# A change to a kernel

A Trainium2 kernel in raw Bass. Each change is traced through the code before it is run; then its result is given, and at the end why.

## The inputs

From the reference program:

~~~python
kernel_name = 'mk_gnn_resnorm_d4_gnn_r64_20ba9a'
~~~

The reference program's inputs, by name, type and shape:

~~~text
x: float32 [50000, 128]
src: int32 [25000]
dst: int32 [25000]
edge_attr_50: float32 [25000, 50]
edge_weight: float32 [25000]
L0_gnn_W_pre: float32 [128, 128]
L0_gnn_b_pre: float32 [128]
L0_gnn_W1: float32 [128, 128]
L0_gnn_b1: float32 [128]
L0_gnn_W2: float32 [128, 128]
L0_gnn_b2: float32 [128]
L0_gnn_gamma: float32 [128]
L0_gnn_beta: float32 [128]
L1_gnn_W: float32 [128, 128]
L1_gnn_b: float32 [128]
L1_gnn_gamma: float32 [128]
L1_gnn_beta: float32 [128]
L2_gnn_W_n2m: float32 [128, 64]
L2_gnn_W_edge: float32 [50, 64]
L2_gnn_W_q: float32 [64, 64]
L2_gnn_b_q: float32 [64]
L2_gnn_W_k: float32 [64, 64]
L2_gnn_b_k: float32 [64]
L2_gnn_W_v: float32 [64, 64]
L2_gnn_b_v: float32 [64]
L2_gnn_W_e: float32 [64, 64]
L2_gnn_W_skip: float32 [64, 64]
L2_gnn_b_skip: float32 [64]
L2_gnn_W_beta: float32 [192, 1]
L2_gnn_W_m2n: float32 [64, 128]
L3_gnn_W1: float32 [128, 128]
L3_gnn_b1: float32 [128]
L3_gnn_W2: float32 [128, 128]
L3_gnn_b2: float32 [128]
~~~

## The kernel

This version passes the check below. Parts that the changes do not touch are left out, as marked.

~~~python
from contextlib import ExitStack
import concourse.bass as bass
from concourse import mybir
from concourse.alu_op_type import AluOpType as ALU
F32, BF16, I32 = mybir.dt.float32, mybir.dt.bfloat16, mybir.dt.int32
ACT = mybir.ActivationFunctionType
P = 128
N, E, D = 50000, 25000, 128
R, M, H = 50, 64, 4
C = M // H
EPS = 1e-5
G = 8
NB = -(-N // (P * G))
# ... lines 14 to 23 left out
W = T * P
EROW = 256
ER = EPAD // EROW
# ... lines 27 to 31 left out
    def slot(self, m):
        return self.c % m
# ... lines 34 to 49 left out
def after(eng, sem, b, lag=0, per=1, n=None):
    value = per * (b.n + 1 - lag)
    if isinstance(value, int):
        if value <= 0:
            return
        value = value if n is None else min(value, per * n)
    eng.wait_ge(sem, value)
def landed(eng, sems, b, per):
    eng.wait_ge(sems[b.slot(len(sems))], per * (b.turn(len(sems)) + 1))
def freed(eng, sems, b, per):
    value = per * b.turn(len(sems))
    if not (isinstance(value, int) and value == 0):
        eng.wait_ge(sems[b.slot(len(sems))], value)
# ... lines 63 to 65 left out
class Steps:
    def __init__(self, eng, sem, per):
        self.eng, self.sem, self.per = eng, sem, per
    def start(self, batch):
        self.batch, self.k = batch, 0
    def made(self, instruction):
        instruction.then_inc(self.sem, 1)
        self.k += 1
        self.eng.wait_ge(self.sem, self.batch * self.per + self.k)
    def end(self):
        assert self.k == self.per, (self.k, self.per)
def pass_semaphores(nc, ctx, prefix):
    made = []
    def sem(name):
        made.append(nc.alloc_semaphore(prefix + name))
        return made[-1]
# ... lines 82 to 86 left out
def carry(eng, sem):
    eng.sem_inc(sem, 1)
def over_tiles(row, tiles=G):
    return row.unsqueeze(1).broadcast_to([P, tiles, row.shape[-1]])
def over_width(cols, width=D):
    return cols.unsqueeze(2).broadcast_to([P, cols.shape[-1], width])
# ... lines 93 to 98 left out
        last = dve.bn_stats(stats[:, t, :], z[:, t, :])
# ... lines 100 to 104 left out
def prepare(nc, k, a):
    with ExitStack() as ctx:
        sb = lambda name, shape, dt=F32: ctx.enter_context(nc.sbuf_tensor(name, shape, dt))
        ps = lambda name, shape: ctx.enter_context(nc.psum_tensor(name, shape, F32))
        sem = pass_semaphores(nc, ctx, "")
# ... lines 110 to 116 left out
        part = sb("part", [ER, EROW], I32)
# ... lines 118 to 137 left out
        bank = [ps(f"turn_{i}", [P, 512]) for i in range(2)]
        mm = [ps(f"product_{i}", [P, 512]) for i in range(5)]
        block = ctx.enter_context(nc.Block())
        @block.sync
        def _(sp):
# ... lines 143 to 149 left out
            sp.dma_start(rows[:, 3, :], a["edge_weight"].rearrange("(r c) -> r c", c=EROW)).then_inc(idx_loaded, 16)
            sp.wait_ge(zero_made, 1)
            for s in range(0, NB, 7):
                sp.dma_start(k["agg"][s * P * G:(s + 7) * P * G, :].rearrange("(b p k) d -> p b (k d)", p=P, k=G),
                             k["zero"][:].unsqueeze(1).broadcast_to([P, 7, G * D])).then_inc(k["agg_zeroed"], 16)
            sp.wait_ge(rows_made, 1)
            sp.dma_start(k["keep_dram"].rearrange("(r c) -> r c", c=EROW), keep_r[:]).then_inc(keep_stored, 16)
            sp.wait_ge(keep_stored, 16)
            sp.dma_start(k["keep"][:], k["keep_dram"].partition_broadcast(P)).then_inc(keep_loaded, 16)
            sp.wait_ge(keep_loaded, 16)
            for s in range(0, NB, 7):
# ... lines 161 to 167 stand in the diff
        columns = [(k["b_pre_c"], a["L0_gnn_b_pre"]), (k["b1_c"], a["L0_gnn_b1"]), (k["gamma1_c"], a["L1_gnn_gamma"]),
                   (k["beta1_c"], a["L1_gnn_beta"]), (bskip_c, a["L2_gnn_b_skip"])]
        wide = [(k["b2_r"], a["L0_gnn_b2"]), (k["gamma0_r"], a["L0_gnn_gamma"]), (k["beta0_r"], a["L0_gnn_beta"]), (k["b_pre_r"], a["L0_gnn_b_pre"]),
                (k["b_l1_r"], a["L1_gnn_b"]), (k["b1_l3_r"], a["L3_gnn_b1"]), (k["b2_l3_r"], a["L3_gnn_b2"])]
        n_weights = len(weights) + len(columns) + 1 + 2
        @block.scalar
        def _(act):
            with nc.allow_non_contiguous_dma(reason="vectors of a few hundred bytes, once"):
                for tile, source in weights:
                    act.dma_start(tile if isinstance(tile, bass.AP) else tile[:], source).then_inc(w_loaded, 16)
                for tile, source in columns:
                    act.dma_start(tile[:], source.unsqueeze(1)).then_inc(w_loaded, 16)
# ... lines 180 to 183 left out
                for tile, source in wide:
                    act.dma_start(tile[:], source.partition_broadcast(P)).then_inc(wide_loaded, 16)
# ... lines 186 to 188 left out
        def _(pool):
            pool.memset(k["zero"][:], 0.0).then_inc(zero_made, 1)
            pool.memset(k["ident"][:], 0.0).then_inc(pool_steps, 1)
            pool.wait_ge(pool_steps, 1)
            pool.affine_select(out=k["ident"][:], in_=k["ident"][:], compare_op=ALU.not_equal, fill=1.0, base=0,
# ... lines 194 to 213 left out
        def bias_parts(dve, steps, out, row):
            w = row.shape[-1]
            steps.made(dve.tensor_copy(bias_hi[:, 0:w], row))
            steps.made(dve.tensor_tensor(bias_a[:, 0:w], row, bias_hi[:, 0:w], ALU.subtract))
            steps.made(dve.tensor_copy(bias_mid[:, 0:w], bias_a[:, 0:w]))
            steps.made(dve.tensor_tensor(bias_a[:, 0:w], bias_a[:, 0:w], bias_mid[:, 0:w], ALU.subtract))
            steps.made(dve.tensor_scalar(bias_b[:, 0:w], bias_hi[:, 0:w], k["ident"][:, 0:1], None, ALU.mult))
            steps.made(dve.scalar_tensor_tensor(bias_b[:, 0:w], bias_mid[:, 0:w], k["ident"][:, 1:2], bias_b[:, 0:w], ALU.mult, ALU.add))
            steps.made(dve.scalar_tensor_tensor(out, over_tiles(bias_a[:, 0:w], 4), k["ident"][:, 2:3], over_tiles(bias_b[:, 0:w], 4),
                                                ALU.mult, ALU.add))
        tables = [k["src_lo"], k["src_hi"], k["src_c"], k["weight_c"], k["dst_lo"], k["dst_hi"], k["last_c"]]
        @block.vector
        def _(dve):
# ... lines 227 to 245 left out
            dve.scalar_tensor_tensor(rows[:, 6, :], rows[:, 6, :], FAR, dst_f[:, 1:EROW + 1], ALU.mult, ALU.add).then_inc(rows_made, 1)
# ... lines 247 to 278 left out
            dve.tensor_copy(k["w_r"][:], mm[3][:, 0:M + 1])
            dve.tensor_copy(k["b_r"][:], mm[4][:, 0:M + 1])
# ... lines 281 to 288 left out
        def _(pe):
# ... lines 290 to 302 left out
            pe.transpose(mm[2][0:M, 0:M], wskip[:], k["ident"][0:M, 0:M]).then_inc(mul_done, 1)
# ... lines 304 to 313 left out
            pe.matmul(mm[4][:, 256:256 + D], lhs[:, 0, :], k["w2"][:], start=True, stop=True).then_inc(mul_done, 1)
def scatter_rows(pool, table, rows, indices, landed):
    for t in range(T):
        pool.indirect_dma_start(table, bass.IndirectOffsetOnAxis(indices[:, t:t + 1], 0), rows[:, t, :], None,
                                bounds_check=NPAD - 1, oob_is_err=False).then_inc(landed, 16)
def gather_rows(pool, rows, table, indices, landed):
    for t in range(T):
        pool.indirect_dma_start(rows[:, t, :], None, table,
                                bass.IndirectOffsetOnAxis(indices[:, t:t + 1], 0)).then_inc(landed, 16)
def edges_layer0(nc, k, a):
    with ExitStack() as ctx:
        sb = lambda name, shape, dt=F32: ctx.enter_context(nc.sbuf_tensor(name, shape, dt))
        ps = lambda name, shape: ctx.enter_context(nc.psum_tensor(name, shape, F32))
        sem = pass_semaphores(nc, ctx, "")
        index_ready, sindex_ready, turned, xt_ready, h_done, h_ready = map(sem, ("e0_index", "e0_sindex", "e0_turned", "e0_xt", "e0_h_done", "e0_h"))
        summed, r_done, r_ready, out_done, out_ready = map(sem, ("e0_summed", "e0_r_done", "e0_r", "e0_out_done", "e0_out"))
        hot_ready, hot_used, out_steps, degree_steps, counted, const = map(sem, ("e0_hot", "e0_hot_used", "e0_out_steps", "e0_degree_steps", "e0_counted", "e0_const"))
# ... lines 331 to 333 left out
        issued = sem("issued")
        gi, si = sb("gi", [P, 2, T], I32), sb("si", [P, 2, T], I32)
        rows = sb("rows0", [P, 2, T, D])
        xt, hs, agg, r1, out = (sb(x, [P, 2, W]) for x in ("xt", "hs", "aggs", "r1", "e0_rows_out"))
# ... lines 338 to 341 left out
        p_t, p_h, p_r, p_o = (ps(x, [P, W]) for x in ("p_t", "p_h", "p_r", "p_o"))
        p_count = [ps("p_count_src", [P, 512]), ps("p_count_dst", [P, 512])]
        block = ctx.enter_context(nc.Block())
        DEPTH = 4
# ... lines 346 to 366 left out
        def _(pe):
# ... lines 368 to 370 left out
            def step(at):
                if b := at(3):
# ... lines 373 to 375 left out
                    pe.matmul(p_r[:], k["w1"][:], agg[:, s, :], start=True, stop=True).then_inc(r_done, 1)
# ... lines 377 to 390 left out
                if b := at(2):
# ... lines 392 to 394 left out
                    pe.matmul(p_h[:], k["w_pre"][:], xt[:, s, :], start=True, stop=True).then_inc(h_done, 1)
# ... lines 396 to 408 left out
        def _(act):
            def step(at):
                if b := at(2):
# ... lines 412 to 414 left out
                    act.activation(xt[:, s, :], p_t[:], ACT.Copy).then_inc(xt_ready, 1)
                if b := at(3):
# ... lines 417 to 419 left out
                    act.activation(r1[:, s, :], p_r[:], ACT.Relu, bias=k["b1_c"][:]).then_inc(r_ready, 1)
                if b := at(2):
# ... lines 422 to 424 left out
                    act.activation(hs[:, s, :], p_h[:], ACT.Identity, bias=k["b_pre_c"][:]).then_inc(h_ready, 1)
# ... lines 426 to 430 left out
        def _(dve):
            out_steps_ = Steps(dve, out_steps, 1)
            dve.wait_ge(const, 1)
            def step(at):
# ... lines 435 to 442 left out
                if b := at(2):
# ... lines 444 to 447 left out
                    dve.tensor_tensor_scan(agg[:, s, :], k["keep"][:, bass.ds(b.n * W, W)], hs[:, s, :],
                                           agg[:, 1 - s, W - 1:W], ALU.mult, ALU.add).then_inc(summed, 1)
                if b := at(3):
# ... lines 451 to 456 left out
                    dve.scalar_tensor_tensor(tiles(out[:, s, :]), tiles(out[:, s, :]), 0.0, over_tiles(k["none0_r"][:], T),
                                             ALU.max, ALU.subtract).then_inc(out_ready, 1)
# ... lines 459 to 469 left out
            dve.tensor_scalar(deg[:, 1, :], p_count[1][:, 0:COLS], 1.0, None, ALU.add).then_inc(deg_ready, 1)
# ... lines 471 to 474 left out
            dve.tensor_tensor(k["sum_w"][:], k["dinv_src"][:], k["valid"][:], ALU.mult).then_inc(degree_steps, 1)
            dve.wait_ge(degree_steps, 3)
            dve.tensor_tensor(k["square_w"][:], k["sum_w"][:], k["sum_w"][:], ALU.mult)
def edges_sum(nc, k, name, source, weighted):
    with ExitStack() as ctx:
        sb = lambda n, shape, dt=F32: ctx.enter_context(nc.sbuf_tensor(name + n, shape, dt))
        ps = lambda n, shape: ctx.enter_context(nc.psum_tensor(name + n, shape, F32))
        sem = pass_semaphores(nc, ctx, name)
# ... lines 483 to 486 left out
        issued = sem("issued")
        gi, si = sb("gi", [P, 2, T], I32), sb("si", [P, 2, T], I32)
        rows = sb("rows", [P, 2, T, D])
        agg, out = sb("sums", [P, 2, W]), sb("out", [P, 2, W])
        p_t, p_o = [ps(f"p_t{i}", [P, W]) for i in range(2)], [ps(f"p_o{i}", [P, W]) for i in range(2)]
        block = ctx.enter_context(nc.Block())
        DEPTH = 4
# ... lines 494 to 565 left out
def edges_attention(nc, k, a):
    with ExitStack() as ctx:
        sb = lambda n, shape, dt=F32: ctx.enter_context(nc.sbuf_tensor("at_" + n, shape, dt))
        ps = lambda n, shape: ctx.enter_context(nc.psum_tensor("at_" + n, shape, F32))
        sem = pass_semaphores(nc, ctx, "at_")
# ... lines 571 to 575 left out
        U = 4
# ... lines 577 to 579 left out
        issued = sem("issued")
        pe_issued = sem("pe_issued")
# ... lines 582 to 596 left out
        DEPTH = 6
# ... lines 598 to 696 left out
        def _(dve):
            dve.wait_ge(const, 4)
            highest, outs = Steps(dve, max_steps, 4), Steps(dve, out_steps, 1)
            def step(at):
# ... lines 701 to 730 left out
                if b := at(4):
# ... lines 732 to 736 left out
                    dve.tensor_tensor_scan(den[:, s, :], change[:, s, 0, :], change[:, s, 1, :],
                                           den[:, 1 - s, W - 1:W], ALU.mult, ALU.add).then_inc(den_summed, 1)
                    after(dve, weighted, b)
                    after(dve, summed, b, lag=1)
                    dve.tensor_tensor_scan(acc[:, s, :], p_d[0:M, :], v_w[:, s, :],
                                           acc[:, 1 - s, W - 1:W], ALU.mult, ALU.add).then_inc(summed, 1)
                if b := at(2):
# ... lines 744 to 747 left out
                    dve.scalar_tensor_tensor(product[:, s, :], p_q[:], k["b_q"][:], vk[:, b.slot(U), :], ALU.add, ALU.mult).then_inc(product_ready, 1)
            pipeline(dve, EB, U, DEPTH, step)
class NodeInput:
    def __init__(self, sem, n_tables, slots, reads_x=False):
        self.sems = [sem(f"loaded{i}") for i in range(slots)]
        self.per, self.reads_x = 16 * n_tables, reads_x
    def landed(self, eng, b):
        s, turn = b.slot(len(self.sems)), b.turn(len(self.sems))
        more = 16 if self.reads_x and b.is_last(NB) else 0
        eng.wait_ge(self.sems[s], self.per * (turn + 1) + more)
    def load(self, sp, tile, table, b, width=D):
        sem = self.sems[b.slot(len(self.sems))]
# ... lines 760 to 765 left out
def nodes_layer0(nc, k, a):
    with ExitStack() as ctx:
        sb = lambda n, shape, dt=F32: ctx.enter_context(nc.sbuf_tensor("n0_" + n, shape, dt))
        ps = lambda n, shape: ctx.enter_context(nc.psum_tensor("n0_" + n, shape, F32))
        sem = pass_semaphores(nc, ctx, "n0_")
        x_turned, xt_ready, h_done, var1, root1, scale1, norm1, beta_done, gamma_done, res_ready = map(
            sem, ("x_turned", "xt_ready", "h_done", "var1", "root1", "scale1", "norm1", "beta_done", "gamma_done", "res_ready"))
        var2, root2, scale2, x1_ready, x1_turned, x1t_ready, y_done, hs_ready, steps1, steps2, norm_steps1, norm_steps2 = map(
            sem, ("var2", "root2", "scale2", "x1_ready", "x1_turned", "x1t_ready", "y_done", "hs_ready", "steps1", "steps2", "norm_steps1", "norm_steps2"))
        U = 4
        source = NodeInput(sem, 2, U, reads_x=True)
        x1_stored, hs_stored = ([sem(f"{n}{i}") for i in range(2)] for n in ("x1_stored", "hs_stored"))
        x, agg, z = (sb(n, [P, U, G, D]) for n in ("x", "agg", "z"))
        xt, x1, x1t, hs = (sb(n, [P, 2, G, D]) for n in ("xt", "x1", "x1t", "hs"))
# ... lines 780 to 783 left out
        p_x, p_h, p_x1, p_y = (ps(n, [P, G, D]) for n in ("p_x", "p_h", "p_x1", "p_y"))
        block = ctx.enter_context(nc.Block())
        DEPTH = 6
# ... lines 787 to 805 left out
        def _(pool):
            def step(at):
                if b := at(2):
                    u = b.slot(U)
                    after(pool, x_turned, b)
                    pool.tensor_tensor(x[:, u], x[:, u], over_tiles(k["beta0_r"][:]), ALU.add).then_inc(beta_done, 1)
                    after(pool, norm1, b)
                    pool.tensor_tensor(z[:, u], z[:, u], over_tiles(k["gamma0_r"][:]), ALU.mult).then_inc(gamma_done, 1)
                    after(pool, beta_done, b)
                    after(pool, gamma_done, b)
                    pool.tensor_tensor(z[:, u], z[:, u], x[:, u], ALU.add).then_inc(res_ready, 1)
            pipeline(pool, NB, U, DEPTH, step)
        @block.tensor
        def _(pe):
            def step(at):
                if b := at(6):
                    after(pe, x1t_ready, b)
                    after(pe, hs_ready, b, lag=1)
                    for t in range(G):
                        last = pe.matmul(p_y[:, t, :], x1t[:, b.slot(2), t, :], k["w_l1"][:], start=t % 4 == 0, stop=False,
                                         skip_group_check=True)
                    for c in range(2):
                        last = pe.matmul(p_y[:, 4 * c:4 * c + 4, :], k["ones_b"][:], k["bias_l1"][:], start=False, stop=True,
                                         skip_group_check=True)
# ... lines 830 to 836 left out
                if b := at(0):
# ... lines 838 to 841 left out
                    last.then_inc(x_turned, 1)
                if b := at(1):
                    after(pe, xt_ready, b)
                    after(pe, norm1, b, lag=1)
                    for t in range(G):
                        pe.matmul(p_h[:, t, :], xt[:, b.slot(2), t, :], k["w_pre"][:], start=t % 4 == 0, stop=False,
                                  skip_group_check=True)
                    for c in range(2):
                        pe.matmul(p_h[:, 4 * c:4 * c + 4, :], k["ident"][:], agg[:, b.slot(U), 4 * c:4 * c + 4, :], start=False, stop=False,
                                  skip_group_check=True)
                        last = pe.matmul(p_h[:, 4 * c:4 * c + 4, :], k["ones_b"][:], k["bias_h"][:], start=False, stop=True,
                                         skip_group_check=True)
# ... lines 854 to 856 left out
        def _(act):
            def step(at):
# ... lines 859 to 865 left out
                if b := at(5):
                    after(act, x1_turned, b)
                    after(act, y_done, b, lag=2)
                    act.activation(x1t[:, b.slot(2)], p_x1[:], ACT.Copy).then_inc(x1t_ready, 1)
                if b := at(0):
                    after(act, x_turned, b)
                    after(act, h_done, b, lag=2)
                    act.activation(xt[:, b.slot(2)], p_x[:], ACT.Copy).then_inc(xt_ready, 1)
# ... lines 874 to 881 left out
                if b := at(3):
                    s = b.slot(2)
                    after(act, var2, b)
                    act.activation(r2[:, s], mv2[:, s, :, 1], ACT.Sqrt, bias=k["eps"][:]).then_inc(root2, 1)
                if b := at(1):
                    s = b.slot(2)
                    after(act, var1, b)
                    act.activation(r1[:, s], mv1[:, s, :, 1], ACT.Sqrt, bias=k["eps"][:]).then_inc(root1, 1)
            pipeline(act, NB, U, DEPTH, step)
        @block.vector
        def _(dve):
            first, second = Steps(dve, steps1, 3), Steps(dve, steps2, 3)
            norm_first, norm_second = Steps(dve, norm_steps1, 1), Steps(dve, norm_steps2, 1)
            def step(at):
                if b := at(2):
# ... lines 897 to 900 left out
                    dve.scalar_tensor_tensor(nm1[:, s], mv1[:, s, :, 0], -0.5, r1[:, s], ALU.mult, ALU.mult).then_inc(scale1, 1)
                if b := at(4):
# ... lines 903 to 906 left out
                    dve.scalar_tensor_tensor(nm2[:, s], mv2[:, s, :, 0], -0.5, r2[:, s], ALU.mult, ALU.mult).then_inc(scale2, 1)
                if b := at(6):
                    after(dve, y_done, b)
                    freed(dve, hs_stored, b, 16)
                    dve.tensor_tensor(hs[:, b.slot(2)], p_y[:], over_width(k["dinv_src"][:, bass.ds(b.n * G, G)]), ALU.mult).then_inc(hs_ready, 1)
# ... lines 912 to 922 left out
def nodes_batch_stats(nc, k, a):
    with ExitStack() as ctx:
        sb = lambda n, shape, dt=F32: ctx.enter_context(nc.sbuf_tensor("bs_" + n, shape, dt))
        ps = lambda n, shape: ctx.enter_context(nc.psum_tensor("bs_" + n, shape, F32))
        sem = pass_semaphores(nc, ctx, "bs_")
        sum_ready, square_ready, used, const, totals, steps_, root, rows_ready, rows_done = map(
            sem, ("sum", "square", "used", "const", "totals", "steps", "root", "rows_ready", "rows_done"))
        U = 4
        source = NodeInput(sem, 2, U)
        h, agg, sq = sb("h", [P, U, G, D]), sb("agg", [P, U, G, D]), sb("sq", [P, 2, G, D])
        zero = sb("zero", [P, P])
        mean, ex2, var, inv, scale, shift = (sb(n, [P, 1]) for n in ("mean", "ex2", "var", "inv", "scale", "shift"))
# ... lines 935 to 937 left out
        DEPTH = 1
# ... lines 939 to 973 left out
        def _(act):
# ... lines 975 to 981 left out
            act.activation(inv[:], var[:], ACT.Sqrt, bias=k["eps"][:]).then_inc(root, 1)
        @block.vector
        def _(dve):
            def step(at):
                if b := at(0):
                    u = b.slot(U)
                    source.landed(dve, b)
                    dve.tensor_tensor(h[:, u], h[:, u], agg[:, u], ALU.add).then_inc(sum_ready, 1)
# ... lines 990 to 997 left out
            dve.wait_ge(root, 1)
# ... lines 999 to 1008 left out
def nodes_layer1(nc, k, a):
    with ExitStack() as ctx:
        sb = lambda n, shape, dt=F32: ctx.enter_context(nc.sbuf_tensor("n1_" + n, shape, dt))
        sem = pass_semaphores(nc, ctx, "n1_")
        sum_ready, scaled, shifted, z_ready, var, root, scale_ready, x2_ready, steps_ = map(
            sem, ("sum", "scaled", "shifted", "z", "var", "root", "scale", "x2", "steps"))
        U = 4
        source = NodeInput(sem, 3, U)
# ... lines 1017 to 1019 left out
        diff = sb("diff", [P, G])
        stats, mv, r, nm = sb("stats", [P, G, 6]), sb("mv", [P, 2, G, 2]), sb("r", [P, 2, G]), sb("nm", [P, 2, G])
        block = ctx.enter_context(nc.Block())
        DEPTH = 2
# ... lines 1024 to 1038 left out
        def _(pool):
            def step(at):
                if b := at(1):
                    u = b.slot(U)
                    after(pool, scaled, b)
                    pool.tensor_tensor(h[:, u], h[:, u], over_tiles(k["bn_shift_r"][:]), ALU.add).then_inc(shifted, 1)
                if b := at(0):
                    u = b.slot(U)
                    source.landed(pool, b)
                    pool.tensor_tensor(h[:, u], h[:, u], agg[:, u], ALU.add).then_inc(sum_ready, 1)
            pipeline(pool, NB, U, DEPTH, step)
        @block.scalar
        def _(act):
            def step(at):
                if b := at(2):
                    s = b.slot(2)
                    after(act, var, b)
                    act.activation(r[:, s], mv[:, s, :, 1], ACT.Sqrt, bias=k["eps"][:]).then_inc(root, 1)
                    after(act, scale_ready, b)
                    freed(act, x2_stored, b, 16)
                    for t in range(G):
                        last = act.activation(x2[:, s, t, :], h[:, b.slot(U), t, :], ACT.Identity, scale=r[:, s, t:t + 1], bias=nm[:, s, t:t + 1])
# ... lines 1061 to 1063 left out
        def _(dve):
            steps = Steps(dve, steps_, 4)
            def step(at):
                if b := at(2):
# ... lines 1068 to 1070 left out
                    dve.scalar_tensor_tensor(h[:, u], h[:, u], 0.0, x[:, u], ALU.max, ALU.add).then_inc(z_ready, 1)
                    after(dve, z_ready, b)
                    node_stats(dve, steps, h[:, u], stats, mv[:, s], diff[:]).then_inc(var, 1)
                if b := at(1):
                    u = b.slot(U)
                    after(dve, sum_ready, b)
                    for t in range(G):
                        last = dve.scalar_tensor_tensor(h[:, u, t, :], h[:, u, t, :], k["dinv_src"][:, bass.ds(b.n * G + t, 1)], k["bn_scale_r"][:],
                                                        ALU.mult, ALU.mult)
                    last.then_inc(scaled, 1)
                if b := at(2):
                    s = b.slot(2)
                    after(dve, root, b)
                    steps.made(dve.reciprocal(r[:, s], r[:, s]))
                    dve.scalar_tensor_tensor(nm[:, s], mv[:, s, :, 0], -0.5, r[:, s], ALU.mult, ALU.mult).then_inc(scale_ready, 1)
                    steps.end()
            pipeline(dve, NB, U, DEPTH, step)
def nodes_layer2(nc, k, a):
    with ExitStack() as ctx:
# ... lines 1090 to 1117 stand in the diff
                if b := at(0):
                    u = b.slot(U)
# ... lines 1120 to 1129 stand in the diff
            all_landed(sp, x3_stored, NB, 16)
            all_landed(sp, hs_stored, NB, 16)
        @block.gpsimd
        def _(pool):
# ... lines 1134 to 1151 stand in the diff
                    after(pool, gate_in, b, lag=2)
                    pool.tensor_tensor(prod[:, s], msg[:, u], over_tiles(k["w_out"][:]), ALU.mult).then_inc(gated, 1)
            pipeline(pool, NB, U, DEPTH, step)
# ... lines 1155 to 1252 stand in the diff
                    dve.tensor_tensor(z[:, s], p_y[:], x[:, u], ALU.add).then_inc(z_ready, 1)
                    after(dve, z_ready, b)
# ... lines 1255 to 1272 stand in the diff
        sb = lambda n, shape, dt=F32: ctx.enter_context(nc.sbuf_tensor("n3_" + n, shape, dt))
        ps = lambda n, shape: ctx.enter_context(nc.psum_tensor("n3_" + n, shape, F32))
        sem = pass_semaphores(nc, ctx, "n3_")
        sum_ready, scaled, g_ready, turned, gt_ready, y_done, y_ready = map(sem, ("sum", "scaled", "g", "turned", "gt", "y_done", "y"))
        U = 4
        source = NodeInput(sem, 2, U)
        stored = [sem(f"stored{i}") for i in range(2)]
        h, agg = sb("h", [P, U, G, D]), sb("agg", [P, U, G, D])
        gt, y = sb("gt", [P, 2, G, D]), sb("y", [P, 2, G, D])
        p_t, p_y = [ps(f"p_t{i}", [P, G, D]) for i in range(2)], [ps(f"p_y{i}", [P, G, D]) for i in range(2)]
        block = ctx.enter_context(nc.Block())
        DEPTH = 3
        @block.sync
        def _(sp):
            def step(at):
                if b := at(0):
                    u = b.slot(U)
                    after(sp, turned, b, lag=U)
                    source.load(sp, h[:, u], k["hs3"], b)
                    source.load(sp, agg[:, u], k["agg"], b)
# ... lines 1293 to 1298 left out
        def _(pool):
            def step(at):
                if b := at(0):
                    u = b.slot(U)
                    source.landed(pool, b)
                    pool.tensor_tensor(h[:, u], h[:, u], agg[:, u], ALU.add).then_inc(sum_ready, 1)
            pipeline(pool, NB, U, DEPTH, step)
        @block.tensor
        def _(pe):
            def step(at):
                if b := at(3):
# ... lines 1310 to 1312 left out
                    for t in range(G):
                        last = pe.matmul(p_y[s][:, t, :], gt[:, s, t, :], k["w2_l3"][:], start=True, stop=True)
                    last.then_inc(y_done, 1)
                if b := at(2):
# ... lines 1317 to 1319 left out
                    for t in range(G):
                        last = pe.transpose(p_t[s][:, t, :], h[:, b.slot(U), t, :], k["ident"][:])
# ... lines 1322 to 1324 left out
        def _(act):
            def step(at):
                if b := at(3):
# ... lines 1328 to 1330 left out
                    act.activation(y[:, s], p_y[s][:], ACT.Copy).then_inc(y_ready, 1)
                if b := at(2):
# ... lines 1333 to 1335 left out
                    act.activation(gt[:, s], p_t[s][:], ACT.Copy).then_inc(gt_ready, 1)
            pipeline(act, NB, U, DEPTH, step)
        @block.vector
        def _(dve):
            def step(at):
                if b := at(1):
# ... lines 1342 to 1348 left out
                    dve.scalar_tensor_tensor(h[:, u], h[:, u], 0.0, over_width(k["dinv_dst"][:, bass.ds(b.n * G, G)]), ALU.max, ALU.mult).then_inc(g_ready, 1)
            pipeline(dve, NB, U, DEPTH, step)
def nodes_layer3_out(nc, k, a):
    with ExitStack() as ctx:
        sb = lambda n, shape, dt=F32: ctx.enter_context(nc.sbuf_tensor("n4_" + n, shape, dt))
        sem = pass_semaphores(nc, ctx, "n4_")
        sum_ready, scaled, z_ready, var, root, scale_ready, out_ready, steps_ = map(
            sem, ("sum", "scaled", "z", "var", "root", "scale", "out", "steps"))
        U = 4
        source = NodeInput(sem, 3, U)
# ... lines 1359 to 1361 left out
        diff = sb("diff", [P, G])
        stats, mv, r, nm = sb("stats", [P, G, 6]), sb("mv", [P, 2, G, 2]), sb("r", [P, 2, G]), sb("nm", [P, 2, G])
        block = ctx.enter_context(nc.Block())
        DEPTH = 2
# ... lines 1366 to 1387 left out
        def _(pool):
            def step(at):
                if b := at(0):
                    u = b.slot(U)
                    source.landed(pool, b)
                    pool.tensor_tensor(h[:, u], h[:, u], agg[:, u], ALU.add).then_inc(sum_ready, 1)
            pipeline(pool, NB, U, DEPTH, step)
        @block.scalar
        def _(act):
            def step(at):
                if b := at(2):
                    s = b.slot(2)
                    after(act, var, b)
                    act.activation(r[:, s], mv[:, s, :, 1], ACT.Sqrt, bias=k["eps"][:]).then_inc(root, 1)
                    after(act, scale_ready, b)
                    freed(act, stored, b, 16)
                    for t in range(G):
                        last = act.activation(out[:, s, t, :], h[:, b.slot(U), t, :], ACT.Identity, scale=r[:, s, t:t + 1], bias=nm[:, s, t:t + 1])
# ... lines 1406 to 1408 left out
        def _(dve):
            steps = Steps(dve, steps_, 5)
            def step(at):
                if b := at(2):
# ... lines 1413 to 1415 left out
                    steps.made(dve.tensor_tensor(h[:, u], h[:, u], x[:, u], ALU.add))
                    node_stats(dve, steps, h[:, u], stats, mv[:, s], diff[:]).then_inc(var, 1)
                if b := at(1):
                    u = b.slot(U)
                    after(dve, sum_ready, b)
                    for t in range(G):
                        last = dve.scalar_tensor_tensor(h[:, u, t, :], h[:, u, t, :], k["dinv_dst"][:, bass.ds(b.n * G + t, 1)], k["b2_l3_r"][:],
                                                        ALU.mult, ALU.add)
                    last.then_inc(scaled, 1)
                if b := at(2):
                    s = b.slot(2)
                    after(dve, root, b)
                    steps.made(dve.reciprocal(r[:, s], r[:, s]))
                    dve.scalar_tensor_tensor(nm[:, s], mv[:, s, :, 0], -0.5, r[:, s], ALU.mult, ALU.mult).then_inc(scale_ready, 1)
                    steps.end()
            pipeline(dve, NB, U, DEPTH, step)
def build(nc, a, passes=99):
    with ExitStack() as ctx:
        made = {}
        for name, shape, dt in (
                ("ident", [P, P], F32), ("zero", [P, G * D], F32), ("eps", [P, 1], F32), ("keep", [P, EPAD], BF16), ("count_iota", [P, COLS], F32),
                ("valid", [P, COLS], F32), ("dinv_src", [P, COLS], F32), ("dinv_dst", [P, COLS], F32),
                ("sum_w", [P, COLS], F32), ("square_w", [P, COLS], F32),
                ("src_lo", [P, ET], F32), ("src_hi", [P, ET], F32), ("src_c", [P, ET], F32), ("weight_c", [P, ET], F32),
# ... lines 1440 to 1446 stand in the diff
                ("b_pre_c", [P, 1], F32), ("b1_c", [P, 1], F32), ("gamma1_c", [P, 1], F32), ("beta1_c", [P, 1], F32),
                ("b2_r", [P, D], F32), ("none0_r", [P, D], F32), ("gamma0_r", [P, D], F32), ("beta0_r", [P, D], F32),
                ("b_pre_r", [P, D], F32), ("b_l1_r", [P, D], F32), ("b1_l3_r", [P, D], F32), ("b2_l3_r", [P, D], F32),
                ("ones_b", [P, P], BF16), ("bias_h", [P, 4, D], BF16), ("bias_l1", [P, 4, D], BF16), ("bias_r", [P, 4, M + 1], BF16),
                ("bn_scale_r", [P, D], F32), ("bn_shift_r", [P, D], F32)):
            made[name] = ctx.enter_context(nc.sbuf_tensor("k_" + name, shape, dt))
        for name, width in (("agg", D), ("agg_m", M), ("x1", D), ("hs1", D), ("x2", D), ("x3", D), ("hs3", D), ("hs4", D)):
            made[name] = nc.dram_tensor("t_" + name, [NPAD, width], F32).ap()
        k = made
        k["keep_dram"] = nc.dram_tensor("t_keep", [EPAD], BF16).ap()
# ... lines 1457 to 1501 left out
~~~

## The check

Each version is built for the chip and then run in the instruction-level simulator with its race detector on. The run must end, and the outputs must be finite and agree with the reference within bounds. A version can fail by a data race, a semaphore race, a deadlock, NaN or inf, wrong values, a read of memory that it has not written, or a refusal by the build. The simulator fills memory that was never written with NaN and refuses most reads of bytes that still belong to an earlier tile.

## Change 1, to the kernel above

~~~diff
--- before.py
+++ after.py
@@ -161,7 +161,7 @@
                 sp.dma_start(k["agg_m"][s * P * G:(s + 7) * P * G, :].rearrange("(b p k) d -> p b (k d)", p=P, k=G),
                              k["zero"][:, 0:G * M].unsqueeze(1).broadcast_to([P, 7, G * M])).then_inc(k["agg_m_zeroed"], 16)
         weights = [(k["w_pre"], a["L0_gnn_W_pre"]), (k["w1"], a["L0_gnn_W1"]), (k["w2"], a["L0_gnn_W2"]), (k["w_l1"], a["L1_gnn_W"]),
-                   (k["w_m2n"], a["L2_gnn_W_m2n"]), (k["w1_l3"], a["L3_gnn_W1"]), (k["w2_l3"], a["L3_gnn_W2"]),
+                   (k["w_m2n"][0:M, :], a["L2_gnn_W_m2n"]), (k["w_m2n"][M:2 * M, :], a["L2_gnn_W_m2n"]), (k["w1_l3"], a["L3_gnn_W1"]), (k["w2_l3"], a["L3_gnn_W2"]),
                    (wn2m, a["L2_gnn_W_n2m"]), (wedge, a["L2_gnn_W_edge"]), (we, a["L2_gnn_W_e"]), (wskip, a["L2_gnn_W_skip"]),
                    (wqkv[:, 0, :], a["L2_gnn_W_q"]), (wqkv[:, 1, :], a["L2_gnn_W_v"]), (wqkv[:, 2, :], a["L2_gnn_W_k"]),
                    (wbeta, a["L2_gnn_W_beta"].rearrange("(j m) o -> m (j o)", m=M))]
@@ -1090,28 +1090,28 @@
         sb = lambda n, shape, dt=F32: ctx.enter_context(nc.sbuf_tensor("n2_" + n, shape, dt))
         ps = lambda n, shape: ctx.enter_context(nc.psum_tensor("n2_" + n, shape, F32))
         sem = pass_semaphores(nc, ctx, "n2_")
-        x_turned, xt_ready, r_done, xr_ready, gated, gate_in, beta_ready, diff_ready, mix_ready = map(
-            sem, ("x_turned", "xt_ready", "r_done", "xr", "gated", "gate_in", "beta", "diff", "mix"))
+        x_turned, xt_ready, r_done, gated, gate_in, beta_ready, diff_ready, mix_ready = map(
+            sem, ("x_turned", "xt_ready", "r_done", "gated", "gate_in", "beta", "diff", "mix"))
         mix_turned, mixt_ready, m_done, z_ready, var, root, scale_ready, x3_ready = map(
             sem, ("mix_turned", "mixt", "m_done", "z", "var", "root", "scale", "x3"))
         x3_turned, x3t_ready, y_done, hs_ready, gate_steps, mix_steps, steps_, pool_steps = map(
             sem, ("x3_turned", "x3t", "y_done", "hs", "gate_steps", "mix_steps", "steps", "pool_steps"))
-        U = 4
+        U = 6
         source = NodeInput(sem, 2, U)
         x3_stored, hs_stored = ([sem(f"{n}{i}") for i in range(2)] for n in ("x3_stored", "hs_stored"))
         x, msg = sb("x", [P, U, G, D]), sb("msg", [P, U, G, M])
         xt, z, x3, x3t, hs = (sb(n, [P, 2, G, D]) for n in ("xt", "z", "x3", "x3t", "hs"))
         prod, mix = sb("prod", [P, 2, G, M]), sb("mix", [P, 2, G, M])
-        xr = sb("xr", [P, 2, G, M + 1])
-        mixt = sb("mixt", [M, 2, G, P])
+        mixt = sb("mixt", [P, 2, G // 2, P])
         gate = sb("gate", [P, 2, G])
         diff = sb("diff", [P, G])
         stats, mv, r, nm = sb("stats", [P, G, 6]), sb("mv", [P, 2, G, 2]), sb("r", [P, 2, G]), sb("nm", [P, 2, G])
         half = sb("half", [P, G])
-        issued, pe_issued = sem("issued"), sem("pe_issued")
-        p_x, p_r, p_mix, p_y = (ps(n, [P, G, D]) for n in ("p_x", "p_r", "p_mix", "p_y"))
+        issued = sem("issued")
+        p_x, p_r, p_y = (ps(n, [P, G, D]) for n in ("p_x", "p_r", "p_y"))
+        p_mix = ps("p_mix", [P, G // 2, P])
         block = ctx.enter_context(nc.Block())
-        DEPTH = 4
+        DEPTH = 6
         @block.sync
         def _(sp):
             def step(at):
@@ -1120,10 +1120,10 @@
                     after(sp, z_ready, b, lag=U)
                     source.load(sp, x[:, u], k["x2"], b)
                     source.load(sp, msg[:, u], k["agg_m"], b, M)
-                if b := at(4):
+                if b := at(6):
                     after(sp, hs_ready, b)
                     sp.dma_start(table_rows(k["hs3"], b.n), flat(hs[:, b.slot(2)])).then_inc(hs_stored[b.slot(2)], 16)
-                if b := at(2):
+                if b := at(4):
                     after(sp, x3_ready, b)
                     sp.dma_start(table_rows(k["x3"], b.n), flat(x3[:, b.slot(2)])).then_inc(x3_stored[b.slot(2)], 16)
             pipeline(sp, NB, U, DEPTH, step)
@@ -1134,18 +1134,17 @@
             pool.memset(half[:], -0.5).then_inc(pool_steps, 1)
             pool.wait_ge(pool_steps, 1)
             def step(at):
-                if b := at(1):
-                    s, u = b.slot(2), b.slot(U)
-                    after(pool, xr_ready, b)
-                    after(pool, mix_turned, b, lag=2)
-                    pool.tensor_tensor(mix[:, s], xr[:, s, :, 0:M], msg[:, u], ALU.subtract).then_inc(diff_ready, 1)
-                if b := at(2):
+                if b := at(4):
                     s = b.slot(2)
                     after(pool, var, b)
                     carry(pool, issued)
                     pool.tensor_scalar(r[:, s], mv[:, s, :, 1], EPS, None, ALU.add).then_inc(pool_steps, 1)
                     pool.wait_ge(pool_steps, b.n + 2)
                     pool.tensor_tensor(r[:, s], r[:, s], half[:], ALU.pow).then_inc(root, 1)
+                if b := at(2):
+                    s, u = b.slot(2), b.slot(U)
+                    after(pool, diff_ready, b)
+                    pool.tensor_tensor(mix[:, s], mix[:, s], msg[:, u], ALU.add).then_inc(mix_ready, 1)
                 if b := at(0):
                     s, u = b.slot(2), b.slot(U)
                     source.landed(pool, b)
@@ -1155,98 +1154,113 @@
         @block.tensor
         def _(pe):
             def step(at):
-                if b := at(4):
+                if b := at(6):
                     after(pe, x3t_ready, b)
-                    after(pe, z_ready, b, lag=-1, n=NB)
+                    after(pe, z_ready, b, lag=-2, n=NB)
                     after(pe, hs_ready, b, lag=1)
                     for t in range(G):
                         last = pe.matmul(p_y[:, t, :], x3t[:, b.slot(2), t, :], k["w1_l3"][:], start=True, stop=True)
                     last.then_inc(y_done, 1)
+                if b := at(0):
+                    source.landed(pe, b)
+                    after(pe, x3t_ready, b, lag=6)
+                    after(pe, xt_ready, b, lag=1)
+                    for t in range(G):
+                        last = pe.transpose(p_x[:, t, :], x[:, b.slot(U), t, :], k["ident"][:])
+                    last.then_inc(x_turned, 1)
+                if b := at(3):
+                    s = b.slot(2)
+                    after(pe, mix_ready, b)
+                    after(pe, mixt_ready, b, lag=1)
+                    for t in range(G // 2):
+                        last = pe.transpose(p_mix[:, t, :], mix[:, s, 2 * t:2 * t + 2, :].rearrange("p k d -> p (k d)"), k["ident"][:])
+                    last.then_inc(mix_turned, 1)
                 if b := at(1):
                     after(pe, xt_ready, b)
-                    after(pe, xr_ready, b, lag=1)
-                    for t in range(G):
-                        last = pe.matmul(p_r[:, t, 0:M + 1], xt[:, b.slot(2), t, :], k["w_r"][:], start=True, stop=True)
+                    after(pe, diff_ready, b, lag=1)
+                    after(pe, gate_in, b, lag=1)
+                    for t in range(G):
+                        pe.matmul(p_r[:, t, 0:M + 1], xt[:, b.slot(2), t, :], k["w_r"][:], start=t % 4 == 0, stop=False,
+                                  skip_group_check=True)
+                    for c in range(2):
+                        last = pe.matmul(p_r[:, 4 * c:4 * c + 4, 0:M + 1], k["ones_b"][:], k["bias_r"][:], start=False, stop=True,
+                                         skip_group_check=True)
                     last.then_inc(r_done, 1)
                 if b := at(3):
+                    after(pe, mixt_ready, b)
+                    after(pe, hs_ready, b, lag=3)
+                    after(pe, z_ready, b, lag=1)
+                    for t in range(G):
+                        part = slice(M * (t % 2), M * (t % 2 + 1))
+                        last = pe.matmul(p_y[:, t, :], mixt[part, b.slot(2), t // 2, :], k["w_m2n"][part, :], start=True, stop=True)
+                    last.then_inc(m_done, 1)
+                if b := at(5):
                     after(pe, x3_ready, b)
-                    after(pe, xt_ready, b, lag=-2, n=NB)
+                    after(pe, xt_ready, b, lag=-5, n=NB)
                     after(pe, x3t_ready, b, lag=1)
                     for t in range(G):
                         last = pe.transpose(p_x[:, t, :], x3[:, b.slot(2), t, :], k["ident"][:])
                     last.then_inc(x3_turned, 1)
-                if b := at(2):
-                    s = b.slot(2)
-                    after(pe, mix_ready, b)
-                    after(pe, mixt_ready, b, lag=1)
-                    carry(pe, pe_issued)
-                    for t in range(G):
-                        last = pe.transpose(p_mix[0:M, t, :], mix[:, s, t, :], k["ident"][:])
-                    last.then_inc(mix_turned, 1)
-                if b := at(0):
-                    source.landed(pe, b)
-                    after(pe, x3t_ready, b, lag=3)
-                    after(pe, xt_ready, b, lag=1)
-                    for t in range(G):
-                        last = pe.transpose(p_x[:, t, :], x[:, b.slot(U), t, :], k["ident"][:])
-                    last.then_inc(x_turned, 1)
-                if b := at(2):
-                    after(pe, mixt_ready, b)
-                    after(pe, hs_ready, b, lag=2)
-                    after(pe, z_ready, b, lag=1)
-                    for t in range(G):
-                        last = pe.matmul(p_y[:, t, :], mixt[:, b.slot(2), t, :], k["w_m2n"][:], start=True, stop=True)
-                    last.then_inc(m_done, 1)
             pipeline(pe, NB, U, DEPTH, step)
         @block.scalar
         def _(act):
             def step(at):
-                if b := at(3):
+                if b := at(2):
+                    s = b.slot(2)
+                    after(act, gate_in, b)
+                    act.activation(gate[:, s], gate[:, s], ACT.Sigmoid).then_inc(beta_ready, 1)
+                if b := at(0):
+                    after(act, x_turned, b)
+                    after(act, r_done, b, lag=2)
+                    act.activation(xt[:, b.slot(2)], p_x[:], ACT.Copy).then_inc(xt_ready, 1)
+                if b := at(3):
+                    after(act, mix_turned, b)
+                    after(act, m_done, b, lag=2)
+                    act.activation(mixt[:, b.slot(2)], p_mix[:], ACT.Copy).then_inc(mixt_ready, 1)
+                if b := at(4):
+                    s = b.slot(2)
+                    after(act, scale_ready, b)
+                    freed(act, x3_stored, b, 16)
+                    after(act, x3_turned, b, lag=2)
+                    for t in range(G):
+                        last = act.activation(x3[:, s, t, :], z[:, s, t, :], ACT.Identity, scale=r[:, s, t:t + 1], bias=nm[:, s, t:t + 1])
+                    last.then_inc(x3_ready, 1)
+                if b := at(5):
                     after(act, x3_turned, b)
                     after(act, y_done, b, lag=2)
                     act.activation(x3t[:, b.slot(2)], p_x[:], ACT.Copy).then_inc(x3t_ready, 1)
-                if b := at(2):
-                    after(act, mix_turned, b)
-                    after(act, m_done, b, lag=2)
-                    act.activation(mixt[:, b.slot(2)], p_mix[0:M], ACT.Copy).then_inc(mixt_ready, 1)
-                if b := at(0):
-                    after(act, x_turned, b)
-                    after(act, r_done, b, lag=2)
-                    act.activation(xt[:, b.slot(2)], p_x[:], ACT.Copy).then_inc(xt_ready, 1)
-                if b := at(1):
-                    s = b.slot(2)
-                    after(act, gate_in, b)
-                    act.activation(gate[:, s], gate[:, s], ACT.Sigmoid).then_inc(beta_ready, 1)
-                if b := at(2):
-                    s = b.slot(2)
-                    after(act, scale_ready, b)
-                    freed(act, x3_stored, b, 16)
-                    after(act, x3_turned, b, lag=2)
-                    for t in range(G):
-                        last = act.activation(x3[:, s, t, :], z[:, s, t, :], ACT.Identity, scale=r[:, s, t:t + 1], bias=nm[:, s, t:t + 1])
-                    last.then_inc(x3_ready, 1)
             pipeline(act, NB, U, DEPTH, step)
         @block.vector
         def _(dve):
             gates, mixes, steps = Steps(dve, gate_steps, 1), Steps(dve, mix_steps, 1), Steps(dve, steps_, 3)
             def step(at):
-                if b := at(4):
+                if b := at(2):
+                    s, u = b.slot(2), b.slot(U)
+                    mixes.start(b.n)
+                    after(dve, r_done, b)
+                    after(dve, mix_turned, b, lag=2)
+                    mixes.made(dve.tensor_tensor(mix[:, s], p_r[:, :, 0:M], msg[:, u], ALU.subtract))
+                    after(dve, beta_ready, b)
+                    dve.tensor_tensor(mix[:, s], mix[:, s], over_width(gate[:, s], M), ALU.mult).then_inc(diff_ready, 1)
+                    mixes.end()
+                if b := at(6):
                     after(dve, y_done, b)
                     freed(dve, hs_stored, b, 16)
                     dve.tensor_tensor(hs[:, b.slot(2)], p_y[:], over_width(k["dinv_dst"][:, bass.ds(b.n * G, G)]), ALU.mult).then_inc(hs_ready, 1)
+                if b := at(4):
+                    s = b.slot(2)
+                    after(dve, root, b)
+                    dve.scalar_tensor_tensor(nm[:, s], mv[:, s, :, 0], -0.5, r[:, s], ALU.mult, ALU.mult).then_inc(scale_ready, 1)
                 if b := at(1):
                     s = b.slot(2)
                     gates.start(b.n)
                     after(dve, gated, b)
-                    after(dve, mix_ready, b, lag=2)
+                    after(dve, diff_ready, b, lag=2)
                     gates.made(dve.tensor_reduce(gate[:, s], prod[:, s], mybir.AxisListType.X, ALU.add))
                     gates.end()
                     after(dve, r_done, b)
-                    after(dve, diff_ready, b, lag=2)
-                    dve.tensor_tensor(xr[:, s], p_r[:, :, 0:M + 1], over_tiles(k["b_r"][:]), ALU.add).then_inc(xr_ready, 1)
-                    after(dve, xr_ready, b)
-                    dve.tensor_tensor(gate[:, s], gate[:, s], xr[:, s, :, M], ALU.add).then_inc(gate_in, 1)
-                if b := at(2):
+                    dve.tensor_tensor(gate[:, s], gate[:, s], p_r[:, :, M], ALU.add).then_inc(gate_in, 1)
+                if b := at(3):
                     s, u = b.slot(2), b.slot(U)
                     after(dve, m_done, b)
                     after(dve, x3_ready, b, lag=2)
@@ -1255,18 +1269,6 @@
                     steps.start(b.n)
                     node_stats(dve, steps, z[:, s], stats, mv[:, s], diff[:]).then_inc(var, 1)
                     steps.end()
-                if b := at(1):
-                    s, u = b.slot(2), b.slot(U)
-                    mixes.start(b.n)
-                    after(dve, diff_ready, b)
-                    after(dve, beta_ready, b)
-                    mixes.made(dve.tensor_tensor(mix[:, s], mix[:, s], over_width(gate[:, s], M), ALU.mult))
-                    mixes.end()
-                    dve.tensor_tensor(mix[:, s], mix[:, s], msg[:, u], ALU.add).then_inc(mix_ready, 1)
-                if b := at(2):
-                    s = b.slot(2)
-                    after(dve, root, b)
-                    dve.scalar_tensor_tensor(nm[:, s], mv[:, s, :, 0], -0.5, r[:, s], ALU.mult, ALU.mult).then_inc(scale_ready, 1)
             pipeline(dve, NB, U, DEPTH, step)
 def nodes_layer3_middle(nc, k, a):
     with ExitStack() as ctx:
@@ -1440,7 +1442,7 @@
                 ("dst_lo", [P, ET], F32), ("dst_hi", [P, ET], F32), ("last_c", [P, ET], F32), ("dst_c", [P, ET], F32),
                 ("gather_i", [P, ET], I32), ("scatter_i", [P, ET], I32), ("dst_i", [P, ET], I32),
                 ("w_pre", [P, D], F32), ("w1", [P, D], F32), ("w2", [P, D], F32), ("w_l1", [P, D], F32),
-                ("w_m2n", [M, D], F32), ("w1_l3", [P, D], F32), ("w2_l3", [P, D], F32),
+                ("w_m2n", [P, D], F32), ("w1_l3", [P, D], F32), ("w2_l3", [P, D], F32),
                 ("w_q", [P, 2 * M], F32), ("w_vk", [P, 2 * M], F32), ("w_ev", [R + 1, 2 * M], F32), ("w_r", [P, M + 1], F32),
                 ("b_q", [P, 1], F32), ("b_r", [P, M + 1], F32), ("w_out", [P, M], F32),
                 ("head_sum", [P, H], F32), ("head_spread", [H, M], F32),
~~~

### Trace

1. The diff, hunk by hunk.
 - `weights`: `k["w_m2n"]` is loaded twice, into partitions 0..63 and 64..127; the list grows by one.
 - `nodes_layer2` storage: U 4→6, DEPTH 4→6. `xr`, `xr_ready` and `pe_issued` go. `mixt` becomes [P, 2, 4, P]; `p_mix` becomes [P, 4, P].
 - sync: hs3 store at stage 6, x3 store at stage 4.
 - gpsimd: root at 4, a new add `mix + msg` at 2; the subtraction goes.
 - tensor: stages 6, 0, 3, 1, 3, 5; `p_r` takes its bias from `ones_b` x `bias_r`; paired mix transposes; half-height m2n matmuls.
 - scalar: stages 2, 0, 3, 4, 5.
 - vector: stages 2, 6, 4, 1, 3; it now reads `p_r` directly.
 - `build`: `w_m2n` is [P, D].

2. Weights. `n_weights = len(weights) + ...` follows the list, and each entry adds 16 to `w_loaded`. The loop takes `tile if isinstance(tile, bass.AP)`, as for `wqkv[:, 0, :]`. Both halves of `w_m2n` are written, 64 + 64 = 128 partitions. The consumer's wait line is left out.

3. Space. PSUM: `p_x`, `p_r`, `p_y` are 8*128*4 = 4096 B, two banks each; `p_mix` is 2048 B, one bank. That is 7 of 8. SBUF: x +8192, msg +4096, xr -4160, mixt -4096, net +4032 B in this pass. The pass holds about 90.6 KB beside the constants; EPAD's line is left out, so no total is formed.

4. `bias_r`. Are its bytes written? It stands in `build` already, and `bias_parts` cuts its scratch to `w = row.shape[-1]`, which suits M+1 = 65. The call itself is left out (281 to 288). Each partition 0, 1, 2 holds a bf16 part of the bias, so a ones matrix sums the parts.

5. The `p_r` group. Tiles t = 0..3 lie in bank 0, 4..7 in bank 1. `start=t % 4 == 0` clears the bank's bits at t = 0 and 4. Tiles 1..3 then meet clear bits and overwrite their 65 columns. The bias matmul writes [P, 4, 65], 260 columns, where bits are set, so it adds. The Trainium skill's PSUM page gives this idiom: `first_mm` only on the first matmul in that bank, with disjoint columns. All columns read later, 0..64, are written.

6. `p_r` reuse. In trip i, PE at(1) writes batch i-1 after `diff_ready` lag 1 and `gate_in` lag 1, both batch i-2. Those cover the two readers: the subtract (its completion is waited for by `mixes.made` before the multiply that increments `diff_ready`) and the gate add. Closed. Each VectorE instruction has one PSUM input.

7. `p_x`. Trip i writes x of batch i, then x3 of batch i-5. The first waits `x3t_ready` lag 6: value i-5, batch i-6, the last x3 user. The second waits `xt_ready` lag -5: value i+1, batch i. At trip 5: b=0, value 6, met in trip 5. At trip 30: b=25, value 31. At trip 49: b=44, 50 clamped to 49. The clamp acts only on ints; in a steady trip, where stage 0 is also valid, i is at most 48 and the value at most 49.

8. `p_y`. Trip i writes y of i-6, then m of i-3. y waits `z_ready` lag -2: value i-3, batch i-4, the previous trip's m reader. m waits `hs_ready` lag 3: value i-5, batch i-6, this trip's y reader. Trip 6: y(0) waits z 3, batch 2, made in trip 5; m(3) waits hs 1. Trip 54: y(48) waits min(51, 49). Closed.

9. Half-height matmuls. `mix[:, s, 2t:2t+2, :]` transposed places tile 2t in partitions 0..63 and 2t+1 in 64..127. `part = M*(t%2)` with `t // 2` matches that for t = 0..7, and lhsT and rhs both start at 0 or 64, legal positions. Open question: t=0 and t=1 use different row halves and write `p_y[:, 0, :]` and `p_y[:, 1, :]`, one bank. The skill's PSUM page says writes from different row tiles into one bank and quadrant at the same time raise a collision. No wait separates them. All are on PE, whose matmuls the TensorE page has completing in program order, yet it also has different row groups overlapping. This stays a real chip hazard; the data are disjoint columns, so it only matters if the simulator models overlap inside the PE array.

10. `mix`, two slots. VectorE writes batch i-2 after `mix_turned` lag 2: value i-3, batch i-4. Pool adds msg after `diff_ready`, PE transposes after `mix_ready`. The sum is (r - msg)*beta + msg, as before. The subtract reads `p_r` after `r_done`, and msg had landed: VectorE's stage 1 waited `gated` for that batch, behind Pool's `source.landed`.

11. `gate` and `prod`. Gate batch i-1 waits `diff_ready` lag 2, batch i-3, whose multiply read the slot. Pool's product waits `gate_in` lag 2, which follows the reduction. Closed.

12. x and msg slots. The load of batch i waits `z_ready` lag 6, batch i-6. That z follows m_done, mixt, mix_turned and mix_ready, so all readers of msg finished; z itself is the last reader of x. Batches live trips i..i+3, inside six slots. `NodeInput` makes six semaphores, 32 per turn.

13. r, nm, mv, z. z of batch i-3 waits `x3_ready` lag 2, batch i-5, which used the same z, r and nm slots and followed nm's read of mv. Root for i-4 waits `var` i-4, hence x3 of i-6. x3 waits its store and `x3_turned` lag 2; x3t waits `y_done` lag 2; xt `r_done` lag 2; mixt `m_done` lag 2. `Steps` counts: mixes 1, gates 1, node_stats 3.

14. Deadlock in trip i. ACT's sigmoid (i-2) needs the previous trip's gate_in. VectorE's diff (i-2) needs that sigmoid. PE: y, x(i), mix transpose need earlier trips; r(i-1) needs diff (i-2). hs needs y; nm needs Pool's root, first on Pool. VectorE's gate needs r(i-1). ACT: xt needs x(i); mixt needs the transpose; then PE's m, VectorE's z, PE's x3 transpose and ACT's x3t follow. No edge points backward.

15. Removed `carry(pe, pe_issued)`. Does any wait need it? The semaphore's name goes with it, and no printed wait uses it. The layer 0 PE stages run pairs of waits without one. Nothing printed depends on it.

16. Weighing. Every reuse found has its wait, the counts close at first, middle and last trips, and no cycle appears. The riskiest access is the pair of row halves into one `p_y` bank; `after(pe, z_ready, b, lag=1)` and `hs_ready` lag 3 close it against other engines, while PE against itself rests on matmuls completing in order. Unseen lines (`pipeline` with U=6, `bias_r`'s producer) leave a smaller doubt. The forecast is a pass, with a bank conflict as the next possibility.

Verdict before the run: it passes the check (chance of passing: 75 in 100).

### Result

The version failed with a data race.

~~~text
PsumBankConflict: PSUM bank conflict (core 0): PE WRITE(n2_p_y) and the earlier PE WRITE(n2_p_y) both use PSUM bank 4, partitions 0-31, and nothing orders them: the earlier instruction is PE instruction #5103 and engine PE is only synchronized with PE instructions through #5092. PSUM collision: two Tensor Engine matmuls from different row tiles (stationary operands at SBUF partitions 0 and 64, tiling mode 64x128) write the same PSUM bank quadrant (partitions 0-127 and 0-127) without ordering. The PE array runs different row tiles of one tiling mode concurrently; on trn2 this is NRT error 1004 (PSUM_COLLISION) at 4 or more fp32 columns per matmul and silently wrong sums at 1-2 columns.
Prior Instruction I-8278 :  PE Matmult wait:S[n2_mixt]>=1 out=[dt.float32@n2_p_y_set:[[1024, 128], [1, 128]]] in=[dt.float32@k_w_m2n_set:[[128, 64], [1, 128]], dt.float32@n2_mixt_set:[[1024, 64], [1, 128]]] start_tensor_calc=True stop_tensor_calc=True tile_size=(64, 128) tile_position=(0, 0) 
Current Instruction I-8279 :  PE Matmult out=[dt.float32@n2_p_y_set+128:[[1024, 128], [1, 128]]] in=[dt.float32@k_w_m2n_set+8192:[[128, 64], [1, 128]], dt.float32@n2_mixt_set+65536:[[1024, 64], [1, 128]]] start_tensor_calc=True stop_tensor_calc=True tile_size=(64, 128) tile_position=(64, 0) 
~~~

## Trying a fix

Step 9 found it: both writes are PE matmuls into `n2_p_y`, bank 4, from row tiles 0 and 64, and PE is synchronized only through #5092. A repair must wait for the even tiles' completion before the odd ones; the `z_ready` lag 1 wait already separates successive batches.

~~~diff
--- before.py
+++ after.py
@@ -1109,4 +1109,5 @@
         half = sb("half", [P, G])
         issued = sem("issued")
+        even_done = sem("even_done")
         p_x, p_r, p_y = (ps(n, [P, G, D]) for n in ("p_x", "p_r", "p_y"))
         p_mix = ps("p_mix", [P, G // 2, P])
@@ -1191,7 +1192,11 @@
                     after(pe, hs_ready, b, lag=3)
                     after(pe, z_ready, b, lag=1)
-                    for t in range(G):
-                        part = slice(M * (t % 2), M * (t % 2 + 1))
-                        last = pe.matmul(p_y[:, t, :], mixt[part, b.slot(2), t // 2, :], k["w_m2n"][part, :], start=True, stop=True)
+                    for h in range(2):
+                        part = slice(M * h, M * (h + 1))
+                        for t in range(h, G, 2):
+                            last = pe.matmul(p_y[:, t, :], mixt[part, b.slot(2), t // 2, :], k["w_m2n"][part, :], start=True, stop=True)
+                        if h == 0:
+                            last.then_inc(even_done, 1)
+                            after(pe, even_done, b)
                     last.then_inc(m_done, 1)
                 if b := at(5):
~~~

The four matmuls of row tile 0 complete before row tile 64 starts, in both banks of `p_y`. `even_done` gains one per batch and the wait asks for b.n + 1, so the count closes and depends only on PE's own earlier work. The pass has one more semaphore, while `xr_ready` and `pe_issued` are gone. A second fault behind the first, in the parts of `nodes_layer2` after this point, is the main risk. Chance of passing: 84 in 100.

The patched version passed the check.

The run confirms that PE's wait on `even_done` satisfies the check for `p_y`; the patched version was not run on a chip. The patch cures the fault and gives up the overlap of even and odd matmuls. One word of the cause is too strong: "must wait for the even tiles' completion". Outputs of the two row halves in separate banks would also do. The printed code shows no other place to mend.

## Why change 1 failed

The Trainium skill's PSUM page decides the case: different row tiles may not write one bank at the same time, and software has to order them. Before change 1 every m2n matmul read a `mixt` of M = 64 partitions, so all of them ran on a single row tile.

A chip would be harmed too: the page reports measured error 1004 from 4 fp32 columns per matmul upward, and each matmul here writes 128.

The trace in hindsight. Step 9 reached the exact pair and then waved it through. It noted "No wait separates them", but said that the hazard "only matters if the simulator models overlap inside the PE array", and step 16 let it rest on "matmuls completing in order".

Completion order is not separation in time: the skill's TensorE page gives start gaps of about 4 ns between matmuls on different row groups, so they overlap. Disjoint columns are no defence either, since the PSUM rule goes by bank and quadrant. Step 16 was right that the `after(pe, z_ready, b, lag=1)` and `hs_ready` waits close the access against other engines, but they stand before the whole loop and order nothing between t = 0 and t = 1. In the patched version the wait on `even_done` stands inside the loop, between the two row halves.

The printed `part` and `p_y[:, t, :]` with D = 128 were enough to decide. The deciding counts of steps 7 and 8 hold. Step 3's 90.6 KB is slightly low: the tiles of the pass come to 90,688 bytes, about 90.7 KB.

To carry over. When a change places the operands of different matmuls at different row tiles, here two partition halves, work out the PSUM bank and quadrant of each output; matmuls from different row tiles of one tiling mode must not write the same bank and quadrant without an ordering between them, and PE queue order does not supply it.
